# A change to a kernel

A Trainium2 kernel in raw Bass. Each change is traced through the code before it is run; then its result is given, and at the end why.

## The inputs

From the reference program:

~~~python
kernel_name = 'mk_adj_resnorm_d2_adj_128_08a8eb'
_drawn_inputs = setup_inputs
def setup_inputs(seed: int = 0):
    np.random.seed(seed)
    _w = jnp.asarray
    def _rec_inputs():
        import jax
        import jax.numpy as jnp
        _gk = jax.random.key(seed)
        x = -0.000929 + 1 * jax.random.normal(jax.random.fold_in(_gk, 1), (2708, 128), jnp.float32)
        _w = (1.0 + jnp.arange(2708, dtype=jnp.float32)) ** -0.5
        _w = _w / _w.mean()
        _pij = jnp.clip(0.00590842 * _w[:, None] * _w[None, :], 0.0, 1.0)
        _a = jax.random.uniform(jax.random.fold_in(_gk, 2), (2708, 2708)) < _pij
        _af = _a.astype(jnp.float32)
        adj = _af
        return x, adj
    x, adj = _rec_inputs()
    def _L0_gnn_setup():
        import jax, jax.numpy as jnp
        import numpy as np
        N, D = (8192, 128)
        EDGE_PROB = 0.005
        COS_EPS = 1e-08
        key = jax.random.key(seed)
        kx, ka = jax.random.split(key)
        x = jax.random.normal(kx, (N, D), dtype=jnp.float32)
        adj = (jax.random.uniform(ka, (N, N)) < EDGE_PROB).astype(jnp.float32)
        return {'t': jnp.float32(0.0), 'x': x, 'adj': adj, 'alpha': jnp.float32(0.5), 'beta': jnp.float32(1.0)}
    _L0_gnn_all = _L0_gnn_setup()
    _L0_gnn_in = {k: v for k, v in _L0_gnn_all.items() if k in ('t', 'alpha', 'beta', )}
    del _L0_gnn_all
    def _L1_gnn_setup():
        import jax, jax.numpy as jnp
        import numpy as np
        N_NODE = 4096
        N_FEA_IN = 128
        N_FEA_OUT = 128
        key = jax.random.key(seed)
        k_x, k_a, k_w, k_att = jax.random.split(key, 4)
        stdv_w = 1.0 / np.sqrt(N_FEA_OUT)
        stdv_a = 1.0 / np.sqrt(2 * N_FEA_OUT)
        X = jax.random.normal(k_x, (N_NODE, N_FEA_IN), dtype=jnp.float32)
        A = jax.random.uniform(k_a, (N_NODE, N_NODE), dtype=jnp.float32)
        W = jax.random.uniform(k_w, (N_FEA_IN, N_FEA_OUT), minval=-stdv_w, maxval=stdv_w, dtype=jnp.float32)
        a = jax.random.uniform(k_att, (1, 2 * N_FEA_OUT), minval=-stdv_a, maxval=stdv_a, dtype=jnp.float32)
        return {'X': X, 'A': A, 'W': W, 'a': a}
    _L1_gnn_all = _L1_gnn_setup()
    _L1_gnn_in = {k: v for k, v in _L1_gnn_all.items() if k in ('W', 'a', )}
    del _L1_gnn_all
    return {
        "x": x,
        "adj": adj,
        "L0_gnn_t": _L0_gnn_in["t"],
        "L0_gnn_alpha": _L0_gnn_in["alpha"],
        "L0_gnn_beta": _L0_gnn_in["beta"],
        "L1_gnn_W": _L1_gnn_in["W"],
        "L1_gnn_a": _L1_gnn_in["a"],
    }
def setup_inputs(seed=0):
    import zlib
    import numpy as np
    out = dict(_drawn_inputs(seed))
    spreads = {}
    factors = {}
    for name, (base, spread) in spreads.items():
        noise = np.random.default_rng([zlib.crc32(name.encode()), seed]).standard_normal(out[name].shape)
        drawn = base * np.exp(spread * noise) if base else spread * noise
        out[name] = jnp.asarray(drawn.astype(out[name].dtype))
    for name, factor in factors.items():
        out[name] = (out[name] * factor).astype(out[name].dtype)
    return out
~~~

## The kernel

This version passes the check below. Parts that the changes do not touch are left out, as marked.

~~~python
from contextlib import ExitStack
import concourse.bass as bass
from concourse import mybir
P = 128
N = 2708
T = 22
NP = T * P
D = 128
LAST = N - (T - 1) * P
CH = [(c * 452, min(452, N - c * 452)) for c in range(6)]
SIMC = [(0, 1024), (1024, 1024), (2048, N - 2048)]
GRP = [(g * 4, min(4, T - g * 4)) for g in range(6)]
XS = 1024.0
SLOPE = 0.01
R1N = 11286
RW = 452
LN_EXP_SET = 6
WN = 4
TINY = 2.0 ** -64
LNZ = -40.0
LN_EPS = 1e-5
COS_EPS = 1e-8
ALU = mybir.AluOpType
ACT = mybir.ActivationFunctionType
AX = mybir.AxisListType
# ... lines 26 to 29 left out
I32 = mybir.dt.int32
class Line:
    def __init__(self, sem):
        self.sem = sem
        self.n = 0
        self.items = []
        self.met = {}
    def wait(self, *marks):
        for mark in marks:
            if mark is None:
                continue
            sem, v = mark
            if self.met.get(id(sem), 0) < v:
                self.met[id(sem)] = v
                self.items.append(("wait", sem, v, None))
    def do(self, fn, *a, **k):
        self.items.append(("quiet", fn, a, k))
    def sig(self, fn, *a, **k):
        self.n += 1
        self.items.append(("sig", fn, a, k))
        return (self.sem, self.n)
    def dma(self, sem, fn, *a, **k):
        self.items.append(("dma", fn, a, (k, sem)))
    def either(self, flag, small, large):
        self.items.append(("either", flag, (small, large), self.n))
        self.n += len(large)
        return (self.sem, self.n)
    def branch(self, eng, steps, base, total):
        for i, (fn, a, k) in enumerate(steps):
            if i:
                eng.wait_ge(self.sem, base + i)
            fn(*a(), **k).then_inc(self.sem, 1 if i + 1 < len(steps) else total - i)
    def emit(self, eng):
        for kind, x, a, k in self.items:
            if kind == "wait":
                eng.wait_ge(x, a)
            elif kind == "either":
                with eng.If(x() == 0):
                    self.branch(eng, a[0], k, len(a[1]))
                with eng.Else():
                    self.branch(eng, a[1], k, len(a[1]))
            elif kind == "quiet":
                x(*a, **k)
            elif kind == "sig":
                x(*a, **k).then_inc(self.sem, 1)
            else:
                x(*a, **k[0]).then_inc(k[1], 16)
def adj_resnorm2_kernel(nc, x, adj, adjT, alpha, beta, W, a, out):
    with ExitStack() as ctx:
        def sb(name, shape, dt=F32):
            return ctx.enter_context(nc.sbuf_tensor(name, shape, dt))
        def sem(name):
            return ctx.enter_context(nc.semaphore(name))
        AT = sb("AT", [P, T, N], BF16)
        R1 = sb("R1", [P, R1N])
        X = sb("X", [P, NP])
        AO = sb("AO", [P, NP])
        XN = sb("XN", [P, NP])
        Wt = sb("Wt", [P, D])
        ident = sb("ident", [P, P])
        ac = sb("ac", [P, 2])[:, :]
        sm = sb("sm", [P, 16])
        st = sb("st", [P, 13, T])
        mx = sb("mx", [P, 2, 4])
        ln = sb("ln", [P, 2, 12])
        ring = sb("ring", [P, 6, RW])
        hb = ring[:, 0:2, 0:D]
        U = sb("U", [P, P], BF16)
        ones = sb("ones", [P, 1], BF16)
# ... lines 99 to 104 left out
        PSALL = ctx.enter_context(nc.psum_tensor("PSALL", [P, 8, 512], F32))
        X3 = X[:, :].rearrange("p (t d) -> p t d", t=T)
        AO3 = AO[:, :].rearrange("p (t d) -> p t d", t=T)
        Ab = [R1[:, s * NP:(s + 1) * NP] for s in range(3)]
        junk = R1[:, 3 * NP:3 * NP + NP // 2].bitcast(BF16)
        ET = [R1[:, 3 * NP + NP // 2 + s * 512:3 * NP + NP // 2 + (s + 1) * 512].rearrange("p (b i) -> p b i", b=4)
              for s in range(2)]
        xnh = XN[:, 0:NP // 2].bitcast(FP16)
        xnl = XN[:, NP // 2:NP].bitcast(FP16)
        xp = R1[:, 0:3 * NP // 2].bitcast(BF16).rearrange("p (t c d) -> p t c d", t=T, c=3)
# ... lines 115 to 120 left out
        XWT = R1[:, 8470:8470 + NP]
# ... lines 122 to 128 left out
        EHL = [AO[:, q * 1408:(q + 1) * 1408].bitcast(BF16) for q in range(2)]
        rest = 3 * NP + WN * P + N // 2
        tZ = [ring[:, q, :] for q in range(3)] + [R1[:, rest + q * RW:rest + (q + 1) * RW] for q in range(2)]
        tL = [ring[:, 3 + q, :] for q in range(3)]
        bcol, sig, eal, one = sm[:, 0:1], sm[:, 1:2], sm[:, 2:3], sm[:, 3:4]
        braw, araw = sm[:, 4:5], sm[:, 5:6]
        epsc = sm[:, 6:7]
        half, mhalf = sm[:, 7:8], sm[:, 8:9]
        tiny, ref, is0 = sm[:, 9:10], sm[:, 10:11], sm[:, 11:12]
        sq, nrm, rn, deg, dis, rs, rrs, scol, srow, cs, rsrt, wu, wl = (st[:, i, :] for i in range(13))
        s_pe, s_dv, s_ac, s_gp = sem("s_pe"), sem("s_dv"), sem("s_ac"), sem("s_gp")
        s_x, s_w, s_const = sem("s_x"), sem("s_w"), sem("s_const")
        s_A = [sem(f"s_A{i}") for i in range(3)]
        s_AT = sem("s_AT")
        s_ATd, s_x1, s_sd, s_sb, s_sc, s_sr, s_rt, s_ct, s_AS, s_Yd, s_Yg = (
            sem(n) for n in ("s_ATd", "s_x1", "s_sd", "s_sb", "s_sc", "s_sr", "s_rt", "s_ct", "s_AS", "s_Yd", "s_Yg"))
        s_x1b, s_xw = sem("s_x1b"), sem("s_xw")
        s_out = [sem(f"s_out{i}") for i in range(2)]
        ATd = nc.dram_tensor("ATd", (NP, N), BF16, kind="Internal").ap()
        x1d = nc.dram_tensor("x1d", (NP, D), F32, kind="Internal").ap()
        sd = nc.dram_tensor("sd", (2, NP), F32, kind="Internal").ap()
        XWd = nc.dram_tensor("XWd", (NP, D + 1), F32, kind="Internal").ap()
        RKd = nc.dram_tensor("RKd", (NP, 2), F32, kind="Internal").ap()
        Yd = nc.dram_tensor("Yd", (NP, D), F32, kind="Internal").ap()
        pe, dv, ac_, gp, sp = Line(s_pe), Line(s_dv), Line(s_ac), Line(s_gp), Line(None)
        V, S, G, TE = nc.vector, nc.scalar, nc.gpsimd, nc.tensor
        sp.dma(s_x, nc.sync.dma_start, X3, x.rearrange("(t p) d -> p t d", p=P))
        x_in = (s_x, 16)
        small = [(Wt[:, :], W), (ac, a),
                 (braw, beta.broadcast_to([P, 1])), (araw, alpha.broadcast_to([P, 1]))]
        A_in = {}
        A_free = {}
        def load_A(it):
            s = it % 3
            if it >= 3:
                sp.wait(A_free[it - 3])
            sp.dma(s_A[s], nc.sync.dma_start, Ab[s], adj[it * P:(it + 1) * P, :])
            A_in[it] = (s_A[s], 16 * (it // 3 + 1))
        load_A(0)
        for dst, src in small:
            sp.dma(s_w, nc.sync.dma_start, dst, src)
        w_in = (s_w, 16 * len(small))
        load_A(1)
        load_A(2)
        m = gp.sig(G.memset, ident[:, :], 0.0)
        gp.wait(m)
        id_ok = gp.sig(G.affine_select, out=ident[:, :], in_=ident[:, :], compare_op=ALU.not_equal, fill=1.0,
                       base=0, pattern=[[-1, P]], channel_multiplier=1)
        gp.sig(G.memset, half, 0.5)
        pc_ok = gp.sig(G.memset, mhalf, -0.5)
        gp.sig(G.memset, tiny, TINY)
        gp.sig(G.memset, ones[:, :], 1.0)
        gp.sig(G.memset, sm[:, 12:16], 0.0)
        gp.sig(G.memset, U[:, :], 1.0)
        m = gp.sig(G.iota, idx[:, 0, :].bitcast(I32), pattern=[[P, T]], base=0, channel_multiplier=1)
        gp.wait(m)
        gp.sig(G.affine_select, out=U[:, :], in_=U[:, :], compare_op=ALU.is_gt, fill=0.0,
               base=0, pattern=[[1, P]], channel_multiplier=-1)
# ... lines 187 to 190 left out
        gp.wait(m)
        cst_ok = gp.sig(G.memset, sm[32:32 + T, 14:15], 1.0)
        gp.wait(cst_ok)
        for kt in range(T):
            gp.dma(s_AT, G.dma_start, AT[:, kt, :], adjT[kt * P:(kt + 1) * P, :])
        AT_in = (s_AT, 16 * T)
        xx = AO3
        dv.wait(x_in)
        m = dv.sig(V.tensor_tensor, xx, X3, X3, ALU.mult)
        dv.wait(m)
        m = dv.sig(V.tensor_reduce, sq, xx, AX.X, ALU.add)
        gp.wait(m, pc_ok)
        m = gp.sig(G.tensor_tensor, nrm, sq, half.broadcast_to([P, T]), ALU.pow)
        dv.wait(m)
        m = dv.sig(V.tensor_scalar, nrm, nrm, COS_EPS, 1.0 / XS, ALU.max, ALU.mult)
        dv.wait(m)
        m = dv.sig(V.reciprocal, rn, nrm)
        dv.wait(m)
        xn_ok = dv.sig(V.tensor_tensor, AO3, X3, rn.unsqueeze(2).broadcast_to([P, T, D]), ALU.mult)
        pe.wait(xn_ok, id_ok)
        free = [None, None]
        split = None
        for g, (t0, nb) in enumerate(GRP):
# ... lines 214 to 221 left out
            dv.wait(h)
            split = free[b] = dv.sig(V.tensor_tensor, xnl[:, c0:c0 + w], PSALL[:, b, 0:w], xnh[:, c0:c0 + w],
                                     ALU.subtract)
        ao_free = m
        ac_.wait(w_in)
        e = ac_.sig(S.activation, eal, araw, ACT.Exp, scale=-1.0)
        dv.wait(e)
        m = dv.sig(V.tensor_scalar, eal, eal, 1.0, None, ALU.add)
        dv.wait(m)
        sig_ok = dv.sig(V.reciprocal, sig, eal)
        dv.wait(w_in)
        bc_ok = dv.sig(V.tensor_scalar, bcol, braw, 1.0 / (XS * XS), None, ALU.mult)
        ps_free = [split, split, split, split]
        pair = 0
        exp_done = {}
        sub_ao = {}
        def sim(it):
            nonlocal pair
            s = it % 3
            ac_.wait(A_in[it])
            d = ac_.sig(S.activation, junk, Ab[s], ACT.Copy, accum_out=deg[:, it:it + 1])
            if it >= 2:
                dv.wait(exp_done[it - 2])
            for c, (c0, w) in enumerate(SIMC):
                b = pair % 2
                pair += 1
                pe.wait(ps_free[b])
                for o in range(0, w, 512):
                    ww = min(512, w - o)
                    dst = PSALL[:, 2 * b + o // 512, 0:ww]
                    k = 0
                    for lh, rh in ((xnh, xnh), (xnh, xnl), (xnl, xnh)):
                        args = (dst, lh[:, it * P:(it + 1) * P], rh[:, c0 + o:c0 + o + ww])
                        kw = dict(start=(k == 0), stop=(k == 2))
                        if k == 2 and o + 512 >= w:
                            m = pe.sig(TE.matmul, *args, **kw)
                        else:
                            pe.do(TE.matmul, *args, **kw)
                        k += 1
                dv.wait(m, A_in[it], d, bc_ok)
                src = PSALL[:, 2 * b:2 * b + 2, :].rearrange("p b n -> p (b n)")[:, 0:w]
                ps_free[b] = l = dv.sig(V.tensor_tensor_reduce, out=Ab[s][:, c0:c0 + w], in0=src,
                                        in1=Ab[s][:, c0:c0 + w], scale=bcol, scalar=-3.4e38,
                                        op0=ALU.mult, op1=ALU.max, accum_out=mx[:, it % 2, c:c + 1])
            dv.wait(l)
            r = dv.sig(V.tensor_reduce, mx[:, it % 2, 3:4], mx[:, it % 2, 0:3], AX.X, ALU.max)
            dv.wait(r)
            r = dv.sig(V.tensor_scalar, mx[:, it % 2, 3:4], mx[:, it % 2, 3:4], -1.0, None, ALU.mult)
            ac_.wait(r)
            exp_done[it] = ac_.sig(S.activation, Ab[s][:, 0:N], Ab[s][:, 0:N], ACT.Exp, bias=mx[:, it % 2, 3:4],
                                   accum_out=rs[:, it:it + 1])
        pt_free = [split, split]
        et_free = [None, None]
        po_free = [None, None]
        tg = 0
        def attend(it):
            nonlocal tg
            s = it % 3
            pe.wait(exp_done[it])
            po = PSALL[:, 6 + it % 2, 0:D]
            pend = None
            def mm(t0, nb, e, ok):
                pe.wait(ok)
                if t0 == 0:
                    pe.wait(po_free[it % 2])
                for q in range(nb):
                    args = (po, ET[e][:, q, :], X3[:, t0 + q, :])
                    kw = dict(start=(t0 + q == 0), stop=(t0 + q == T - 1))
                    if q == nb - 1:
                        et_free[e] = pe.sig(TE.matmul, *args, **kw)
                    else:
                        pe.do(TE.matmul, *args, **kw)
            for t0, nb in GRP:
                b = tg % 2
                pe.wait(pt_free[b])
                for q in range(nb):
                    src = Ab[s][:, (t0 + q) * P:(t0 + q + 1) * P]
                    dst = PSALL[:, 4 + b, q * P:(q + 1) * P]
                    if q == nb - 1:
                        m = pe.sig(TE.transpose, dst, src, ident[:, :])
                    else:
                        pe.do(TE.transpose, dst, src, ident[:, :])
                if pend is not None:
                    mm(*pend)
                ev = dv if tg % 2 else ac_
                ev.wait(m, et_free[b])
                dstv = ET[b][:, 0:nb, :].rearrange("p b i -> p (b i)")
                srcv = PSALL[:, 4 + b, 0:nb * P]
                if tg % 2:
                    ok = dv.sig(V.tensor_copy, dstv, srcv)
                else:
                    ok = ac_.sig(S.activation, dstv, srcv, ACT.Copy)
                pt_free[b] = ok
                pend = (t0, nb, b, ok)
                tg += 1
            A_free[it] = m
            mm(*pend)
            att = et_free[pend[2]]
            dv.wait(exp_done[it])
            r = dv.sig(V.reciprocal, rrs[:, it:it + 1], rs[:, it:it + 1])
            dv.wait(r, att, ao_free)
            po_free[it % 2] = sub_ao[it] = dv.sig(V.scalar_tensor_tensor, AO3[:, it, :], po, rrs[:, it:it + 1],
                                                  X3[:, it, :], ALU.mult, ALU.subtract)
        sim(0)
        for it in range(T):
            if it + 1 < T:
                sim(it + 1)
            attend(it)
            if it + 3 < T:
                load_A(it + 3)
            if it == 12:
                sp.wait(AT_in)
                for q in range(2):
                    sp.dma(s_ATd, nc.sync.dma_start,
                           ATd[q * 11 * P:(q + 1) * 11 * P, :].rearrange("(t p) n -> p t n", p=P),
                           AT[:, q * 11:(q + 1) * 11, :])
        def split3(src3, dst, tmp, first, slices):
            done = []
            for (t0, nt) in slices:
                sl = src3[:, t0:t0 + nt, :]
                dv.wait(*first)
                h = dv.sig(V.tensor_copy, dst[:, t0:t0 + nt, 0, :], sl)
                dv.wait(h)
                r = dv.sig(V.tensor_tensor, sl, sl, dst[:, t0:t0 + nt, 0, :], ALU.subtract)
                dv.wait(r)
                h = dv.sig(V.tensor_copy, dst[:, t0:t0 + nt, 1, :], sl)
                dv.wait(h)
                done.append(dv.sig(V.tensor_tensor, dst[:, t0:t0 + nt, 2, :], sl, dst[:, t0:t0 + nt, 1, :],
                                   ALU.subtract))
            return done
        SL = [(0, 6), (6, 6), (12, 6), (18, 4)]
        xd3 = R1[:, 3 * NP:4 * NP].rearrange("p (t d) -> p t d", t=T)
        att_end = et_free[(tg - 1) % 2]
        dv.wait(att_end)
        m = dv.sig(V.tensor_scalar, dis, deg, 1.0, None, ALU.max)
        gp.wait(m)
        m = gp.sig(G.tensor_tensor, dis, dis, mhalf.broadcast_to([P, T]), ALU.pow)
        dv.wait(m)
        m = dv.sig(V.tensor_tensor, xd3, X3, dis.unsqueeze(2).broadcast_to([P, T, D]), ALU.mult)
        xp_ok = split3(xd3, xp, None, (m,), SL)
        bank_free = [sub_ao[T - 1]] * 8
        sq_dve = sub_ao[T - 1]
        hb_free = [None, None]
        x1_ok = {}
        def spread(it, parts_ok, bank, xp):
            mrow = P if it < T - 1 else LAST
            pe.wait(bank_free[bank])
            for jt in range(T):
                for (t0, nt), ok in zip(SL, parts_ok):
                    if jt == t0:
                        pe.wait(ok)
                args = (PSALL[0:mrow, bank, 0:3 * D], AT[:, jt, it * P:it * P + mrow],
                        xp[:, jt, :, :].rearrange("p c d -> p (c d)"))
                kw = dict(start=(jt == 0), stop=(jt == T - 1))
                if jt == T - 1:
                    m = pe.sig(TE.matmul, *args, **kw)
                else:
                    pe.do(TE.matmul, *args, **kw)
            return m, mrow, PSALL[0:mrow, bank, 0:3 * D].rearrange("p (c d) -> p d c", c=3)
        def norm(h, mrow, it, dst, ok):
            s = it % 2
            dv.wait(ok)
            b = dv.sig(V.bn_stats, ln[0:mrow, s, 0:6], h)
            dv.wait(b)
# ... lines 386 to 389 left out
            b = gp.sig(G.tensor_tensor, ln[0:mrow, s, 9:10], ln[0:mrow, s, 8:9], mhalf[0:mrow, :], ALU.pow)
            return b, (lambda: (dv.wait(b), dv.sig(V.tensor_scalar, dst, h, ln[0:mrow, s, 6:7],
                                                   ln[0:mrow, s, 9:10], ALU.subtract, ALU.mult))[1])
        pe.wait(AT_in)
        late = None
        gz = gp.sig(G.memset, hb[:, :, :], 0.0)
        def layer0_tail(it, m, mrow, view):
            s = it % 2
            hh = hb[0:mrow, s, :]
            dv.wait(m, hb_free[s], sig_ok, gz)
            r = dv.sig(V.tensor_reduce, hh, view, AX.X, ALU.add)
            bank_free[it % 4] = r
            dv.wait(r)
            r = dv.sig(V.scalar_tensor_tensor, hh, hh, dis[0:mrow, it:it + 1], X3[0:mrow, it, :],
                       ALU.mult, ALU.subtract)
            dv.wait(r)
            r = dv.sig(V.scalar_tensor_tensor, hh, AO3[0:mrow, it, :], sig[0:mrow, :], hh, ALU.mult, ALU.add)
            dv.wait(r)
            r = dv.sig(V.tensor_tensor, hh, hh, X3[0:mrow, it, :], ALU.add)
            return norm(hh, mrow, it, AO3[0:mrow, it, :], r)
        def flush(item):
            it, fin = item
            if it == T - 1:
                z = dv.sig(V.memset, AO3[:, it, :], 0.0)
                dv.wait(z)
            x1_ok[it] = hb_free[it % 2] = fin()
        for it in range(T):
# ... lines 417 to 425 left out
        p2_end = m
        sp.wait(x1_ok[T - 1])
        sp.dma(s_x1, nc.sync.dma_start, x1d.rearrange("(t p) d -> p t d", p=P), AO3)
        bfree = dict((b, x1_ok[T - 1]) for b in range(8))
        xwn_ok = srow_ok = None
        dv.wait(p2_end)
        for g, (t0, nb) in enumerate(GRP):
# ... lines 433 to 474 left out
        for which, bc, per, bank, slot in (("r", rb, srow, 6, 1), ("c", cb, scol, 7, 2)):
            for lt in range(T):
# ... lines 477 to 481 left out
                C = Cb[q]
# ... lines 483 to 552 left out
        bfree = {0: rank_ok["c"], 1: rank_ok["c"]}
        for g, (t0, nb) in enumerate(GRP):
# ... lines 555 to 594 left out
        lof, hif, bf, ff = (winf[0:1, q * T:(q + 1) * T] for q in range(4))
# ... lines 596 to 641 left out
        for c, (c0, w) in enumerate(CH):
# ... lines 643 to 650 left out
        def window(e, reg):
            def load(jt):
                reg["lo"] = e.value_load(win[0:1, jt:jt + 1], min_val=0, max_val=T)
                reg["hi"] = e.value_load(win[0:1, T + jt:T + jt + 1], min_val=0, max_val=T)
            return load
        def place(e, reg):
            def load(jt):
                reg["base"] = e.value_load(win[0:1, 2 * T + jt:2 * T + jt + 1], min_val=0, max_val=T - WN)
                reg["wide"] = e.value_load(win[0:1, 3 * T + jt:3 * T + jt + 1], min_val=0, max_val=1)
            return load
# ... lines 661 to 666 left out
            def now(*a):
                return lambda: a
            def at(part):
                return lambda reg: part[:, bass.ds(reg["base"], WN), :]
# ... lines 671 to 702 left out
        def mixed(s, b, c0, w):
            with TE.If(preg["lo"] < preg["hi"]):
                with TE.Fori(preg["lo"], preg["hi"]) as k:
                    a = AT[:, bass.ds(k, 1), c0:c0 + w].rearrange("p o j -> p (o j)")
                    for part in range(2):
                        TE.matmul(PSALL[:, b, 0:w], den_b[s][:, bass.ds(k, 1), part, :].rearrange("p o j -> p (o j)"),
                                  a, start=False, stop=False)
# ... lines 710 to 714 left out
        def tz(u):
            return tZ[u % 5][:, 0:CH[steps[u][1]][1]]
        def tl(u):
            return tL[u % 3][:, 0:CH[steps[u][1]][1]]
# ... lines 719 to 735 left out
        def scores(u):
            jt, c = steps[u]
            c0, w = CH[c]
            ac_.wait(view_ok["r"], cs_ok, z_free[u % 5])
            z = ac_.sig(S.activation, tz(u), rb[:, c0:c0 + w], ACT.Identity, bias=cs[:, jt:jt + 1])
            dv.wait(z)
            leaky_ok[u] = dv.sig(V.scalar_tensor_tensor, tz(u), tz(u), SLOPE, tz(u), ALU.mult, ALU.max)
        def quotient(u):
            gp.wait(ln_ok[u], leaky_ok[u])
            sub_ok[u] = gp.sig(G.tensor_tensor, tz(u), tz(u), tl(u), ALU.subtract)
        def expo(u):
            ac_.wait(sub_ok[u])
            exp_ok[u] = ac_.sig(S.activation, tz(u), tz(u), ACT.Exp)
        def guard(u):
            dv.wait(exp_ok[u])
            l_free[u % 3] = g_ok[u] = dv.sig(V.scalar_tensor_tensor, tz(u), tl(u), LNZ, tz(u), ALU.is_gt, ALU.mult)
# ... lines 752 to 761 left out
        LAG = 3
# ... lines 763 to 778 left out
        YT = R1[:, 0:NP]
# ... lines 780 to 784 left out
        for c, (c0, w) in enumerate(CH):
# ... lines 786 to 792 left out
        bfree = {0: yt_a, 1: yt_a}
        for g, (t0, nb) in enumerate(GRP):
# ... lines 795 to 800 left out
            bfree[b] = y3_ok = dv.sig(V.tensor_copy, Y3[:, t0:t0 + nb, :],
                                      PSALL[:, b, 0:nb * P].rearrange("p (b d) -> p b d", b=nb))
        sp.wait(y3_ok, y_end)
        sp.dma(s_Yd, nc.sync.dma_start, Yd.rearrange("(t p) d -> p t d", p=P), Y3)
        sp.dma(s_x1b, nc.sync.dma_start, AO3, x1d.rearrange("(t p) d -> p t d", p=P))
# ... lines 806 to 811 left out
        bank_free = [y3_ok] * 8
        outs = {}
        late = None
        def store(item):
            it, mrow, fin = item
            ok = fin()
            sp.wait(ok)
            sp.dma(s_out[it % 2], nc.sync.dma_start, out[it * P:it * P + mrow, :], hb[0:mrow, it % 2, :])
            outs[it] = (s_out[it % 2], 16 * (it // 2 + 1))
        for it in range(T):
            m, mrow, view = spread(it, xp_ok, it % 4, xp)
            s = it % 2
            hh = hb[0:mrow, s, :]
            dv.wait(m, outs.get(it - 2), x1b_ok)
            r = dv.sig(V.tensor_reduce, hh, view, AX.X, ALU.add)
            bank_free[it % 4] = r
# ... lines 828 to 832 left out
            late = (it, mrow, fin)
        store(late)
        sp.wait(outs[T - 1], outs[T - 2])
        sp.wait(AT_in)
        block = ctx.enter_context(nc.Block())
        @block.sync
        def _(eng):
            sp.emit(eng)
        @block.gpsimd
        def _(eng):
            gp.emit(eng)
        @block.scalar
        def _(eng):
            eng.add_instruction(mybir.InstLoadActFuncSet(act_func_set_id=LN_EXP_SET, engine=mybir.EngineType.Activation,
                                                         name=nc.get_next_instruction_name()))
            ac_.emit(eng)
        @block.vector
        def _(eng):
            dv.emit(eng)
        @block.tensor
        def _(eng):
            pe.emit(eng)
def kernel(x, adj, L0_gnn_t, L0_gnn_alpha, L0_gnn_beta, L1_gnn_W, L1_gnn_a):
# ... lines 856 to 859 left out
    x, adj = np.asarray(x), np.asarray(adj)
    xr = np.zeros((NP, D), x.dtype)
    xr[:N] = x
    ar = np.zeros((NP, NP), adj.dtype)
    ar[:N, :N] = adj
    at = np.zeros((NP, N), adj.dtype)
    at[:N] = adj.T
    arrays = {
        "x": xr, "adj": ar, "adjT": at,
        "alpha": np.asarray(L0_gnn_alpha).reshape(1, 1), "beta": np.asarray(L0_gnn_beta).reshape(1, 1),
        "W": np.ascontiguousarray(L1_gnn_W), "a": np.ascontiguousarray(np.asarray(L1_gnn_a).reshape(2, D).T),
    }
    args = [nc.dram_tensor(f"in_{k}", v.shape, mybir.dt.from_np(v.dtype), kind="ExternalInput").ap()
            for k, v in arrays.items()]
    args.append(nc.dram_tensor("out_0", (N, D), F32, kind="ExternalOutput").ap())
# ... lines 875 to 878 left out
~~~

## The check

Each version is built for the chip and then run in the instruction-level simulator with its race detector on. The run must end, and the outputs must be finite and agree with the reference within bounds. A version can fail by a data race, a semaphore race, a deadlock, NaN or inf, wrong values, a read of memory that it has not written, or a refusal by the build. The simulator fills memory that was never written with NaN and refuses most reads of bytes that still belong to an earlier tile.

## Change 1, to the kernel above

~~~diff
--- before.py
+++ after.py
@@ -8,7 +8,6 @@
 D = 128
 LAST = N - (T - 1) * P
 CH = [(c * 452, min(452, N - c * 452)) for c in range(6)]
-SIMC = [(0, 1024), (1024, 1024), (2048, N - 2048)]
 GRP = [(g * 4, min(4, T - g * 4)) for g in range(6)]
 XS = 1024.0
 SLOPE = 0.01
@@ -18,6 +17,7 @@
 WN = 4
 TINY = 2.0 ** -64
 LNZ = -40.0
+BETA_PLAIN = 16.0
 LN_EPS = 1e-5
 COS_EPS = 1e-8
 ALU = mybir.AluOpType
@@ -54,14 +54,25 @@
         self.items.append(("either", flag, (small, large), self.n))
         self.n += len(large)
         return (self.sem, self.n)
+    def fork(self, flag, since, n, other):
+        mine = self.items[since:]
+        del self.items[since:]
+        self.items.append(("fork", flag, (mine, other), self.n - n))
     def branch(self, eng, steps, base, total):
         for i, (fn, a, k) in enumerate(steps):
             if i:
                 eng.wait_ge(self.sem, base + i)
             fn(*a(), **k).then_inc(self.sem, 1 if i + 1 < len(steps) else total - i)
-    def emit(self, eng):
-        for kind, x, a, k in self.items:
-            if kind == "wait":
+    def emit(self, eng, items=None):
+        for kind, x, a, k in (self.items if items is None else items):
+            if kind == "fork":
+                with eng.If(x() == 0):
+                    self.emit(eng, a[0])
+                with eng.Else():
+                    line, last = a[1]
+                    line.emit(eng)
+                    last().then_inc(self.sem, k)
+            elif kind == "wait":
                 eng.wait_ge(x, a)
             elif kind == "either":
                 with eng.If(x() == 0):
@@ -74,7 +85,7 @@
                 x(*a, **k).then_inc(self.sem, 1)
             else:
                 x(*a, **k[0]).then_inc(k[1], 16)
-def adj_resnorm2_kernel(nc, x, adj, adjT, alpha, beta, W, a, out):
+def adj_resnorm2_kernel(nc, x, adjT, alpha, beta, W, a, out):
     with ExitStack() as ctx:
         def sb(name, shape, dt=F32):
             return ctx.enter_context(nc.sbuf_tensor(name, shape, dt))
@@ -90,7 +101,7 @@
         ac = sb("ac", [P, 2])[:, :]
         sm = sb("sm", [P, 16])
         st = sb("st", [P, 13, T])
-        mx = sb("mx", [P, 2, 4])
+        flag = sb("flag", [1, 1], I32)
         ln = sb("ln", [P, 2, 12])
         ring = sb("ring", [P, 6, RW])
         hb = ring[:, 0:2, 0:D]
@@ -105,10 +116,12 @@
         PSALL = ctx.enter_context(nc.psum_tensor("PSALL", [P, 8, 512], F32))
         X3 = X[:, :].rearrange("p (t d) -> p t d", t=T)
         AO3 = AO[:, :].rearrange("p (t d) -> p t d", t=T)
-        Ab = [R1[:, s * NP:(s + 1) * NP] for s in range(3)]
-        junk = R1[:, 3 * NP:3 * NP + NP // 2].bitcast(BF16)
-        ET = [R1[:, 3 * NP + NP // 2 + s * 512:3 * NP + NP // 2 + (s + 1) * 512].rearrange("p (b i) -> p b i", b=4)
-              for s in range(2)]
+        xh = AO[:, 0:NP // 2].bitcast(BF16).rearrange("p (t d) -> p t d", t=T)
+        xl = AO[:, NP // 2:NP].bitcast(BF16).rearrange("p (t d) -> p t d", t=T)
+        Mb = R1[:, 0:NP]
+        AOT = R1[:, 4224:4224 + NP]
+        ES = R1[:, 7040:7040 + NP]
+        Fp = [R1[:, o + q * RW:o + (q + 1) * RW].bitcast(BF16) for o in (NP, 9856) for q in range(3)]
         xnh = XN[:, 0:NP // 2].bitcast(FP16)
         xnl = XN[:, NP // 2:NP].bitcast(FP16)
         xp = R1[:, 0:3 * NP // 2].bitcast(BF16).rearrange("p (t c d) -> p t c d", t=T, c=3)
@@ -130,16 +143,16 @@
         rest = 3 * NP + WN * P + N // 2
         tZ = [ring[:, q, :] for q in range(3)] + [R1[:, rest + q * RW:rest + (q + 1) * RW] for q in range(2)]
         tL = [ring[:, 3 + q, :] for q in range(3)]
-        bcol, sig, eal, one = sm[:, 0:1], sm[:, 1:2], sm[:, 2:3], sm[:, 3:4]
+        bcol, sig, eal, mone = sm[:, 0:1], sm[:, 1:2], sm[:, 2:3], sm[:, 3:4]
         braw, araw = sm[:, 4:5], sm[:, 5:6]
         epsc = sm[:, 6:7]
         half, mhalf = sm[:, 7:8], sm[:, 8:9]
         tiny, ref, is0 = sm[:, 9:10], sm[:, 10:11], sm[:, 11:12]
+        onec, colsum = sm[:, 15:16], is0
         sq, nrm, rn, deg, dis, rs, rrs, scol, srow, cs, rsrt, wu, wl = (st[:, i, :] for i in range(13))
         s_pe, s_dv, s_ac, s_gp = sem("s_pe"), sem("s_dv"), sem("s_ac"), sem("s_gp")
         s_x, s_w, s_const = sem("s_x"), sem("s_w"), sem("s_const")
-        s_A = [sem(f"s_A{i}") for i in range(3)]
-        s_AT = sem("s_AT")
+        s_AT = [sem(f"s_AT{i}") for i in range(T)]
         s_ATd, s_x1, s_sd, s_sb, s_sc, s_sr, s_rt, s_ct, s_AS, s_Yd, s_Yg = (
             sem(n) for n in ("s_ATd", "s_x1", "s_sd", "s_sb", "s_sc", "s_sr", "s_rt", "s_ct", "s_AS", "s_Yd", "s_Yg"))
         s_x1b, s_xw = sem("s_x1b"), sem("s_xw")
@@ -156,20 +169,9 @@
         x_in = (s_x, 16)
         small = [(Wt[:, :], W), (ac, a),
                  (braw, beta.broadcast_to([P, 1])), (araw, alpha.broadcast_to([P, 1]))]
-        A_in = {}
-        A_free = {}
-        def load_A(it):
-            s = it % 3
-            if it >= 3:
-                sp.wait(A_free[it - 3])
-            sp.dma(s_A[s], nc.sync.dma_start, Ab[s], adj[it * P:(it + 1) * P, :])
-            A_in[it] = (s_A[s], 16 * (it // 3 + 1))
-        load_A(0)
         for dst, src in small:
             sp.dma(s_w, nc.sync.dma_start, dst, src)
         w_in = (s_w, 16 * len(small))
-        load_A(1)
-        load_A(2)
         m = gp.sig(G.memset, ident[:, :], 0.0)
         gp.wait(m)
         id_ok = gp.sig(G.affine_select, out=ident[:, :], in_=ident[:, :], compare_op=ALU.not_equal, fill=1.0,
@@ -178,7 +180,9 @@
         pc_ok = gp.sig(G.memset, mhalf, -0.5)
         gp.sig(G.memset, tiny, TINY)
         gp.sig(G.memset, ones[:, :], 1.0)
-        gp.sig(G.memset, sm[:, 12:16], 0.0)
+        gp.sig(G.memset, sm[:, 12:15], 0.0)
+        gp.sig(G.memset, sm[:, 3:4], -1.0)
+        gp.sig(G.memset, sm[:, 15:16], 1.0)
         gp.sig(G.memset, U[:, :], 1.0)
         m = gp.sig(G.iota, idx[:, 0, :].bitcast(I32), pattern=[[P, T]], base=0, channel_multiplier=1)
         gp.wait(m)
@@ -191,9 +195,11 @@
         gp.wait(m)
         cst_ok = gp.sig(G.memset, sm[32:32 + T, 14:15], 1.0)
         gp.wait(cst_ok)
-        for kt in range(T):
-            gp.dma(s_AT, G.dma_start, AT[:, kt, :], adjT[kt * P:(kt + 1) * P, :])
-        AT_in = (s_AT, 16 * T)
+        def load_AT(kt):
+            gp.dma(s_AT[kt], G.dma_start, AT[:, kt, :], adjT[kt * P:(kt + 1) * P, :])
+        AT_in = [(s_AT[kt], 16) for kt in range(T)]
+        for kt in range(4):
+            load_AT(kt)
         xx = AO3
         dv.wait(x_in)
         m = dv.sig(V.tensor_tensor, xx, X3, X3, ALU.mult)
@@ -201,6 +207,8 @@
         m = dv.sig(V.tensor_reduce, sq, xx, AX.X, ALU.add)
         gp.wait(m, pc_ok)
         m = gp.sig(G.tensor_tensor, nrm, sq, half.broadcast_to([P, T]), ALU.pow)
+        for kt in range(4, T):
+            load_AT(kt)
         dv.wait(m)
         m = dv.sig(V.tensor_scalar, nrm, nrm, COS_EPS, 1.0 / XS, ALU.max, ALU.mult)
         dv.wait(m)
@@ -222,7 +230,15 @@
             dv.wait(h)
             split = free[b] = dv.sig(V.tensor_tensor, xnl[:, c0:c0 + w], PSALL[:, b, 0:w], xnh[:, c0:c0 + w],
                                      ALU.subtract)
-        ao_free = m
+        ac_.wait(m)
+        h = ac_.sig(S.activation, xh, X3, ACT.Copy)
+        gp.wait(h)
+        x_ok = gp.sig(G.tensor_tensor, xl, X3, xh, ALU.subtract)
+        pe.wait(cst_ok)
+        for t in range(T):
+            m = pe.sig(TE.matmul, PSALL[:, 6, 0:1], X3[:, t, :], onec, start=(t == 0), stop=(t == T - 1))
+        dv.wait(m)
+        cs_ready = dv.sig(V.tensor_copy, colsum, PSALL[:, 6, 0:1])
         ac_.wait(w_in)
         e = ac_.sig(S.activation, eal, araw, ACT.Exp, scale=-1.0)
         dv.wait(e)
@@ -231,110 +247,156 @@
         sig_ok = dv.sig(V.reciprocal, sig, eal)
         dv.wait(w_in)
         bc_ok = dv.sig(V.tensor_scalar, bcol, braw, 1.0 / (XS * XS), None, ALU.mult)
-        ps_free = [split, split, split, split]
-        pair = 0
-        exp_done = {}
-        sub_ao = {}
-        def sim(it):
-            nonlocal pair
-            s = it % 3
-            ac_.wait(A_in[it])
-            d = ac_.sig(S.activation, junk, Ab[s], ACT.Copy, accum_out=deg[:, it:it + 1])
-            if it >= 2:
-                dv.wait(exp_done[it - 2])
-            for c, (c0, w) in enumerate(SIMC):
-                b = pair % 2
-                pair += 1
-                pe.wait(ps_free[b])
-                for o in range(0, w, 512):
-                    ww = min(512, w - o)
-                    dst = PSALL[:, 2 * b + o // 512, 0:ww]
-                    k = 0
-                    for lh, rh in ((xnh, xnh), (xnh, xnl), (xnl, xnh)):
-                        args = (dst, lh[:, it * P:(it + 1) * P], rh[:, c0 + o:c0 + o + ww])
-                        kw = dict(start=(k == 0), stop=(k == 2))
-                        if k == 2 and o + 512 >= w:
-                            m = pe.sig(TE.matmul, *args, **kw)
-                        else:
-                            pe.do(TE.matmul, *args, **kw)
-                        k += 1
-                dv.wait(m, A_in[it], d, bc_ok)
-                src = PSALL[:, 2 * b:2 * b + 2, :].rearrange("p b n -> p (b n)")[:, 0:w]
-                ps_free[b] = l = dv.sig(V.tensor_tensor_reduce, out=Ab[s][:, c0:c0 + w], in0=src,
-                                        in1=Ab[s][:, c0:c0 + w], scale=bcol, scalar=-3.4e38,
-                                        op0=ALU.mult, op1=ALU.max, accum_out=mx[:, it % 2, c:c + 1])
-            dv.wait(l)
-            r = dv.sig(V.tensor_reduce, mx[:, it % 2, 3:4], mx[:, it % 2, 0:3], AX.X, ALU.max)
-            dv.wait(r)
-            r = dv.sig(V.tensor_scalar, mx[:, it % 2, 3:4], mx[:, it % 2, 3:4], -1.0, None, ALU.mult)
-            ac_.wait(r)
-            exp_done[it] = ac_.sig(S.activation, Ab[s][:, 0:N], Ab[s][:, 0:N], ACT.Exp, bias=mx[:, it % 2, 3:4],
-                                   accum_out=rs[:, it:it + 1])
-        pt_free = [split, split]
-        et_free = [None, None]
-        po_free = [None, None]
-        tg = 0
-        def attend(it):
-            nonlocal tg
-            s = it % 3
-            pe.wait(exp_done[it])
-            po = PSALL[:, 6 + it % 2, 0:D]
-            pend = None
-            def mm(t0, nb, e, ok):
-                pe.wait(ok)
-                if t0 == 0:
-                    pe.wait(po_free[it % 2])
-                for q in range(nb):
-                    args = (po, ET[e][:, q, :], X3[:, t0 + q, :])
-                    kw = dict(start=(t0 + q == 0), stop=(t0 + q == T - 1))
-                    if q == nb - 1:
-                        et_free[e] = pe.sig(TE.matmul, *args, **kw)
-                    else:
-                        pe.do(TE.matmul, *args, **kw)
-            for t0, nb in GRP:
-                b = tg % 2
-                pe.wait(pt_free[b])
-                for q in range(nb):
-                    src = Ab[s][:, (t0 + q) * P:(t0 + q + 1) * P]
-                    dst = PSALL[:, 4 + b, q * P:(q + 1) * P]
-                    if q == nb - 1:
-                        m = pe.sig(TE.transpose, dst, src, ident[:, :])
-                    else:
-                        pe.do(TE.transpose, dst, src, ident[:, :])
-                if pend is not None:
-                    mm(*pend)
-                ev = dv if tg % 2 else ac_
-                ev.wait(m, et_free[b])
-                dstv = ET[b][:, 0:nb, :].rearrange("p b i -> p (b i)")
-                srcv = PSALL[:, 4 + b, 0:nb * P]
-                if tg % 2:
-                    ok = dv.sig(V.tensor_copy, dstv, srcv)
+        m = dv.sig(V.tensor_tensor, eal[0:1, :], braw[0:1, :], braw[0:1, :], ALU.mult)
+        dv.wait(m)
+        m = dv.sig(V.tensor_scalar, eal[0:1, :], eal[0:1, :], BETA_PLAIN ** 2, None, ALU.is_gt)
+        dv.wait(m)
+        flag_ok = dv.sig(V.tensor_copy, flag[:, :], eal[0:1, :])
+        def attention(pe, dv, ac_, gp, shifted):
+            zf, ff, bf = [None] * 6, [None] * 6, {6: cs_ready, 7: cs_ready}
+            u = 0
+            unit = [(jt, c) for jt in range(T) for c in range(len(CH))]
+            def logits(jt, c, b):
+                rows = P if jt < T - 1 else LAST
+                c0, w = CH[c]
+                pe.wait(split, bf[b])
+                for k, (lh, rh) in enumerate(((xnh, xnh), (xnh, xnl), (xnl, xnh))):
+                    args = (PSALL[0:rows, b, 0:w], lh[:, jt * P:jt * P + rows], rh[:, c0:c0 + w])
+                    m = (pe.sig if k == 2 else pe.do)(TE.matmul, *args, start=(k == 0), stop=(k == 2))
+                return m, rows, c0, w
+            if shifted:
+                for u, (jt, c) in enumerate(unit):
+                    b = 6 + u % 2
+                    m, rows, c0, w = logits(jt, c, b)
+                    z = ring[0:rows, u % 6, 0:w]
+                    M = Mb[0:rows, c0:c0 + w]
+                    dv.wait(m, AT_in[jt], bc_ok, zf[u % 6])
+                    bf[b] = m = dv.sig(V.scalar_tensor_tensor, z, PSALL[0:rows, b, 0:w], bcol[0:rows, :],
+                                       AT[0:rows, jt, c0:c0 + w], ALU.mult, ALU.mult)
+                    dv.wait(m)
+                    zf[u % 6] = m = dv.sig(V.tensor_copy, M, z) if jt == 0 else \
+                        dv.sig(V.tensor_tensor, M, M, z, ALU.max)
+                    dv.wait(m)
+                o, dg = R1[:, NP:NP + P], R1[:, NP + P:NP + 2 * P]
+                o_ok = gp.sig(G.memset, o, 1.0)
+                for t in range(T):
+                    cols = P if t < T - 1 else LAST
+                    M = Mb[:, t * P:t * P + cols]
+                    pe.wait(m, id_ok, o_ok)
+                    m = pe.sig(TE.transpose, PSALL[0:cols, 6, 0:P], M, ident[:, :])
+                    dv.wait(m, id_ok)
+                    m = dv.sig(V.tensor_reduce, eal[0:cols, :], PSALL[0:cols, 6, 0:P], AX.X, ALU.max)
+                    dv.wait(m)
+                    m = dv.sig(V.tensor_scalar, dg[0:cols, :], ident[0:cols, :], eal[0:cols, :], None, ALU.mult)
+                    pe.wait(m)
+                    m = pe.sig(TE.matmul, PSALL[:, 7, 0:cols], o[0:cols, :], dg[0:cols, 0:cols], start=True, stop=True)
+                    dv.wait(m)
+                    m = dv.sig(V.tensor_copy, M, PSALL[:, 7, 0:cols])
+                ff = [m] * 6
+                bf = {6: m, 7: m}
+            e_ok, f_ok, s_ok = {}, {}, {}
+            es_free = None
+            def expo(u):
+                nonlocal es_free
+                jt, c = unit[u]
+                b = 6 + u % 2
+                m, rows, c0, w = logits(jt, c, b)
+                z = ring[0:rows, u % 6, 0:w]
+                a = AT[0:rows, jt, c0:c0 + w]
+                dv.wait(m, AT_in[jt], bc_ok, zf[u % 6], s_ok.get(u - 6))
+                if shifted:
+                    bf[b] = m = dv.sig(V.scalar_tensor_tensor, z, PSALL[0:rows, b, 0:w], bcol[0:rows, :], a,
+                                       ALU.mult, ALU.mult)
+                    dv.wait(m)
+                    m = dv.sig(V.tensor_tensor, z, z, Mb[0:rows, c0:c0 + w], ALU.subtract)
+                    ac_.wait(m)
+                    e = ac_.sig(S.activation, z, z, ACT.Exp)
                 else:
-                    ok = ac_.sig(S.activation, dstv, srcv, ACT.Copy)
-                pt_free[b] = ok
-                pend = (t0, nb, b, ok)
-                tg += 1
-            A_free[it] = m
-            mm(*pend)
-            att = et_free[pend[2]]
-            dv.wait(exp_done[it])
-            r = dv.sig(V.reciprocal, rrs[:, it:it + 1], rs[:, it:it + 1])
-            dv.wait(r, att, ao_free)
-            po_free[it % 2] = sub_ao[it] = dv.sig(V.scalar_tensor_tensor, AO3[:, it, :], po, rrs[:, it:it + 1],
-                                                  X3[:, it, :], ALU.mult, ALU.subtract)
-        sim(0)
-        for it in range(T):
-            if it + 1 < T:
-                sim(it + 1)
-            attend(it)
-            if it + 3 < T:
-                load_A(it + 3)
-            if it == 12:
-                sp.wait(AT_in)
-                for q in range(2):
-                    sp.dma(s_ATd, nc.sync.dma_start,
-                           ATd[q * 11 * P:(q + 1) * 11 * P, :].rearrange("(t p) n -> p t n", p=P),
-                           AT[:, q * 11:(q + 1) * 11, :])
+                    bf[b] = m = dv.sig(V.tensor_tensor, z, PSALL[0:rows, b, 0:w], a, ALU.mult)
+                    ac_.wait(m, bc_ok)
+                    e = ac_.sig(S.activation, z, z, ACT.Exp, scale=bcol[0:rows, :])
+                ac_.wait(e, ff[u % 6])
+                fh = Fp[u % 6][0:rows, 0:w]
+                if shifted:
+                    h = ac_.sig(S.activation, fh, z, ACT.Copy)
+                else:
+                    ac_.wait(cst_ok)
+                    h = ac_.sig(S.activation, fh, z, ACT.Identity, bias=mone[0:rows, :])
+                e_ok[u] = h
+                gp.wait(e)
+                S_ = ES[0:rows, c0:c0 + w]
+                s_ok[u] = gp.sig(G.tensor_copy, S_, z) if jt == 0 else gp.sig(G.tensor_tensor, S_, S_, z, ALU.add)
+            def low(u):
+                jt, c = unit[u]
+                rows, w = (P if jt < T - 1 else LAST), CH[c][1]
+                z, F = ring[0:rows, u % 6, 0:w], Fp[u % 6]
+                dv.wait(e_ok[u])
+                if shifted:
+                    f = dv.sig(V.tensor_tensor, F[0:rows, RW:RW + w], z, F[0:rows, 0:w], ALU.subtract)
+                else:
+                    f = dv.sig(V.scalar_tensor_tensor, F[0:rows, RW:RW + w], z, 1.0, F[0:rows, 0:w],
+                               ALU.subtract, ALU.subtract)
+                f_ok[u] = zf[u % 6] = f
+            def gather(u):
+                jt, c = unit[u]
+                rows, w = (P if jt < T - 1 else LAST), CH[c][1]
+                F = Fp[u % 6]
+                pe.wait(f_ok[u], x_ok)
+                for k, (xx, o) in enumerate(((xh, 0), (xl, 0), (xh, RW))):
+                    m = (pe.sig if k == 2 else pe.do)(TE.matmul, PSALL[:, c, 0:w], xx[0:rows, jt, :],
+                                                      F[0:rows, o:o + w], start=(jt == 0 and k == 0),
+                                                      stop=(jt == T - 1 and k == 2))
+                ff[u % 6] = m
+                return m
+            n = len(unit)
+            for u in range(n + 3):
+                if u < n:
+                    expo(u)
+                if 0 <= u - 1 < n:
+                    low(u - 1)
+                if u >= 3:
+                    m = gather(u - 3)
+            for c, (c0, w) in enumerate(CH):
+                ev = dv if c % 2 else ac_
+                ev.wait(m, cs_ready)
+                dst, src = AOT[:, c0:c0 + w], PSALL[:, c, 0:w]
+                if c % 2 and shifted:
+                    t_d = dv.sig(V.tensor_copy, dst, src)
+                elif c % 2:
+                    t_d = dv.sig(V.tensor_scalar, dst, src, colsum, None, ALU.add)
+                elif shifted:
+                    t_a = ac_.sig(S.activation, dst, src, ACT.Copy)
+                else:
+                    t_a = ac_.sig(S.activation, dst, src, ACT.Identity, bias=colsum)
+            return m, t_a, t_d, s_ok[n - 1], bf
+        def beta_flag(e, reg):
+            def load():
+                reg["beta"] = e.value_load(flag[0:1, 0:1], min_val=0, max_val=1)
+            return load
+        main_lines, engines = (pe, dv, ac_, gp), (TE, V, S, G)
+        regs = ({}, {}, {}, {})
+        marks = []
+        for line, e, reg in zip(main_lines, engines, regs):
+            line.wait(flag_ok)
+            line.do(beta_flag(e, reg))
+            marks.append((len(line.items), line.n))
+        other = tuple(Line(sem(f"s_{q}2")) for q in ("pe", "dv", "ac", "gp"))
+        attention(*other, True)
+        ends = [(o.sem, o.n) for o in other]
+        for o in other:
+            o.wait(*ends)
+        att_end, t_a, t_d, es_ok, sim_free = attention(*main_lines, False)
+        last_steps = (lambda: TE.matmul(PSALL[0:1, 6, 0:1], onec, onec, start=True, stop=True),
+                      lambda: V.memset(eal[:, :], 0.0),
+                      lambda: S.activation(st[:, 6, 0:1], ident[:, 0:1], ACT.Copy),
+                      lambda: G.memset(st[:, 6, 1:2], 0.0))
+        for line, reg, (since, n), o, last in zip(main_lines, regs, marks, other, last_steps):
+            line.fork((lambda reg: lambda: reg["beta"])(reg), since, n, (o, last))
+        all_free = [(line.sem, line.n) for line in main_lines]
+        sp.wait(*AT_in)
+        for q in range(2):
+            sp.dma(s_ATd, nc.sync.dma_start, ATd[q * 11 * P:(q + 1) * 11 * P, :].rearrange("(t p) n -> p t n", p=P),
+                   AT[:, q * 11:(q + 1) * 11, :])
         def split3(src3, dst, tmp, first, slices):
             done = []
             for (t0, nt) in slices:
@@ -351,16 +413,53 @@
             return done
         SL = [(0, 6), (6, 6), (12, 6), (18, 4)]
         xd3 = R1[:, 3 * NP:4 * NP].rearrange("p (t d) -> p t d", t=T)
-        att_end = et_free[(tg - 1) % 2]
-        dv.wait(att_end)
+        z_ok = gp.sig(G.memset, AOT[:, N:NP], 0.0)
+        pe.wait(*all_free)
+        dv.wait(*all_free)
+        for t in range(T):
+            rows = P if t < T - 1 else LAST
+            m = pe.sig(TE.matmul, PSALL[0:rows, 6, t:t + 1], ES[:, t * P:t * P + rows], onec, start=True, stop=True)
+        z1 = dv.sig(V.memset, rs, 1.0)
+        z2 = dv.sig(V.memset, deg, 0.0)
+        dv.wait(m, z1, z2)
+        rd = [dv.sig(V.tensor_copy, rs[:, 0:T - 1], PSALL[:, 6, 0:T - 1]),
+              dv.sig(V.tensor_copy, rs[0:LAST, T - 1:T], PSALL[0:LAST, 6, T - 1:T])]
+        dv.wait(*rd)
+        rs_ok = dv.sig(V.reciprocal, rrs, rs)
+        pe.wait(cst_ok, *AT_in)
+        for t in range(T):
+            rows = P if t < T - 1 else LAST
+            for jt in range(T):
+                args = (PSALL[0:rows, 7, t:t + 1], AT[:, jt, t * P:t * P + rows], ones[:, :])
+                m = (pe.sig if jt == T - 1 else pe.do)(TE.matmul, *args, start=(jt == 0), stop=(jt == T - 1))
+        dv.wait(m)
+        rd = [dv.sig(V.tensor_copy, deg[:, 0:T - 1], PSALL[:, 7, 0:T - 1]),
+              dv.sig(V.tensor_copy, deg[0:LAST, T - 1:T], PSALL[0:LAST, 7, T - 1:T])]
+        dv.wait(*rd)
         m = dv.sig(V.tensor_scalar, dis, deg, 1.0, None, ALU.max)
         gp.wait(m)
         m = gp.sig(G.tensor_tensor, dis, dis, mhalf.broadcast_to([P, T]), ALU.pow)
         dv.wait(m)
         m = dv.sig(V.tensor_tensor, xd3, X3, dis.unsqueeze(2).broadcast_to([P, T, D]), ALU.mult)
+        bfree = {0: t_a, 1: t_d}
+        ao_marks = []
+        def attn_rows():
+            for g, (t0, nb) in enumerate(GRP):
+                b = g % 2
+                pe.wait(bfree[b], z_ok, t_a, t_d)
+                for q in range(nb):
+                    m = pe.sig(TE.transpose, PSALL[:, b, q * P:(q + 1) * P], AOT[:, (t0 + q) * P:(t0 + q + 1) * P],
+                               ident[:, :])
+                sl = AO3[:, t0:t0 + nb, :]
+                dv.wait(m, rs_ok)
+                bfree[b] = m = dv.sig(V.tensor_tensor, sl, PSALL[:, b, 0:nb * P].rearrange("p (b d) -> p b d", b=nb),
+                                      rrs[:, t0:t0 + nb].unsqueeze(2).broadcast_to([P, nb, D]), ALU.mult)
+                dv.wait(m)
+                ao_ok = dv.sig(V.tensor_tensor, sl, sl, X3[:, t0:t0 + nb, :], ALU.subtract)
+            return ao_ok
         xp_ok = split3(xd3, xp, None, (m,), SL)
-        bank_free = [sub_ao[T - 1]] * 8
-        sq_dve = sub_ao[T - 1]
+        ao_ok = attn_rows()
+        bank_free = [ao_ok] * 8
         hb_free = [None, None]
         x1_ok = {}
         def spread(it, parts_ok, bank, xp):
@@ -390,13 +489,13 @@
             b = gp.sig(G.tensor_tensor, ln[0:mrow, s, 9:10], ln[0:mrow, s, 8:9], mhalf[0:mrow, :], ALU.pow)
             return b, (lambda: (dv.wait(b), dv.sig(V.tensor_scalar, dst, h, ln[0:mrow, s, 6:7],
                                                    ln[0:mrow, s, 9:10], ALU.subtract, ALU.mult))[1])
-        pe.wait(AT_in)
+        pe.wait(*AT_in)
         late = None
         gz = gp.sig(G.memset, hb[:, :, :], 0.0)
         def layer0_tail(it, m, mrow, view):
             s = it % 2
             hh = hb[0:mrow, s, :]
-            dv.wait(m, hb_free[s], sig_ok, gz)
+            dv.wait(m, hb_free[s], sig_ok, gz, ao_ok)
             r = dv.sig(V.tensor_reduce, hh, view, AX.X, ALU.add)
             bank_free[it % 4] = r
             dv.wait(r)
@@ -833,7 +932,7 @@
             late = (it, mrow, fin)
         store(late)
         sp.wait(outs[T - 1], outs[T - 2])
-        sp.wait(AT_in)
+        sp.wait(*AT_in)
         block = ctx.enter_context(nc.Block())
         @block.sync
         def _(eng):
@@ -860,12 +959,10 @@
     x, adj = np.asarray(x), np.asarray(adj)
     xr = np.zeros((NP, D), x.dtype)
     xr[:N] = x
-    ar = np.zeros((NP, NP), adj.dtype)
-    ar[:N, :N] = adj
     at = np.zeros((NP, N), adj.dtype)
     at[:N] = adj.T
     arrays = {
-        "x": xr, "adj": ar, "adjT": at,
+        "x": xr, "adjT": at,
         "alpha": np.asarray(L0_gnn_alpha).reshape(1, 1), "beta": np.asarray(L0_gnn_beta).reshape(1, 1),
         "W": np.ascontiguousarray(L1_gnn_W), "a": np.ascontiguousarray(np.asarray(L1_gnn_a).reshape(2, D).T),
     }
~~~

### Trace

1. Hunks in order.
 - Constants: `SIMC` goes, `BETA_PLAIN = 16.0` comes.
 - `Line`: `fork` added, `emit` takes an item list.
 - Signature: `adj` dropped.
 - SBUF: `mx` goes, `flag` [1,1] int32 comes.
 - Views: `Ab`, `junk`, `ET` replaced by `xh`, `xl` (over AO) and `Mb`, `AOT`, `ES`, `Fp` (over R1).
 - `sm`: col 3 becomes `mone`, col 11 also `colsum`, col 15 `onec`.
 - Semaphores: `s_A` gone, `s_AT` becomes 22 semaphores, four `s_*2` added.
 - Loads: adj loads gone; adjT loads split 4 + 18.
 - Prologue: x split, column sum (bank 6), flag.
 - `sim`/`attend` replaced by `attention`, emitted twice, with a fork.
 - Row sums (bank 6), degrees (bank 7), `attn_rows` (banks 0, 1), new waits.
 - Host: `adj` dropped.

2. R1 map in fp32 columns. `Mb` is 0..2816, `Fp[0..2]` 2816..4172, `AOT` 4224..7040, `ES` 7040..9856, `Fp[3..5]` 9856..11212; R1N is 11286. No overlap inside attention, except `o, dg` at 2816..3072, used in the shifted pass before its `Fp` writes. Each `Fp` has 904 bf16: high at 0..452, low at 452..904. SBUF loses 32 bytes and gains 4 before padding, so space is unaffected in substance.

3. Prologue. Does `xh` overwrite AO while it is still read? `ac_.wait(m)` takes the mark that formerly was `ao_free = m`, the gate that freed AO. `gp.wait(h)` orders `xl` after `xh`. The column sum contracts nodes, giving [128,1] in bank 6; split used banks 0 and 1. `onec` and `mone` are memset before `cst_ok`, for which `pe.wait(cst_ok)` and `ac_.wait(cst_ok)` wait. Padded x rows are zero on the host.

4. Flag. `eal[0:1]` is rewritten after `V.reciprocal, sig, eal` with no wait on `sig_ok`. Is that a race? It is a write after a read by an earlier instruction of the same engine. The Trainium skill's PSUM page says that the engine's queue is strict FIFO, and its vector page warns about read-after-write; here the later write goes behind a start gap and an intervening `bcol` instruction, so its write cannot overtake a one-element read. The read-after-write pairs all have `dv.wait(m)`. For beta 1.0, 1 > 256 is false, so flag is 0. All four engines wait `flag_ok` before `value_load`, and none of its inputs waits for anything behind that wait.

5. Fork on the run path. `x() == 0` emits the plain items, so counts on `s_pe`, `s_dv`, `s_ac`, `s_gp` advance as recorded. The shifted items sit on separate semaphores and do not run. The else branch ends with `last().then_inc(self.sem, k)`: k is 264 on PE, 267 on vector and scalar, 132 on gpsimd. Does an increment of 267 build? This stays a residual risk. The shifted operands have legal shapes: the transpose goes to [cols,128], and `o[0:cols,:]` with `dg[0:cols,0:cols]` gives [128,cols].

6. Plain loop, 132 units, u%6 equal to c, banks 6 and 7 alternating.
 - u=0: PE waits `split` and `cs_ready`, writes bank 6, 128x452. Vector multiplies by AT after `AT_in[0]` into ring 0. Scalar exponentiates with `scale=bcol`, then writes E-1 to Fp 0. Gpsimd copies E to ES.
 - u=3: `gather(0)` waits `f_ok[0], x_ok`, writes bank 0 with start.
 - u=6: ring 0 is rewritten after `zf[0]` (low of 0, which waited `e_ok[0]`) and `s_ok.get(0)`. Scalar waits `ff[0]`, set at iteration 3, before rewriting Fp 0. The low half follows through `e_ok`.
 - u=131: jt 21, 20 rows, 448 columns; `gather(131)` has stop and contracts 20 rows.

7. Does ES accumulate without a wait? Unit 6 reads S_ written by unit 0 on gpsimd, whose cores run apart. `gp.wait(e)` waits for an exp behind a vector instruction that waited `s_ok.get(u - 6)`; the chain closes it, and the partitions are core-local as well.

8. Deadlock? PE order is logits(u), gather(u-3). logits(u) needs only the evacuation of u-2. Vector order is product(u), low(u-1); product(u) needs ES of u-6. Scalar at u needs gather(u-6), emitted at iteration u-3. Every dependence points back in each queue.

9. Banks and collisions. Gathers use 0..5 while vector reads 6 or 7. Banks 0..5 accumulate 22x3 matmuls each, with one start per bank. Evacuation waits the last gather; vector takes odd banks, scalar even. PE then waits `all_free` before touching 6 again.

10. After the fork. PE writes 22 single columns to bank 6, each `start=True`: clearing written-bits leaves data, so earlier columns survive. Degrees use 22 successive groups in bank 7, each finished before the next start clears the bits. Vector reads bank 6 after the last column. `rs` is memset to 1 and `deg` to 0 under `dv.wait(m, z1, z2)`, so the 108 padding rows of tile 21 are defined. AT rows past 2708 are zero.

11. Overwrites. `xd3` (8448..11264) covers part of ES and Fp 3..5: it comes after the degree mark, and PE had read ES before that. `xp` (0..4224) covers Mb and Fp 0..2 after `all_free`, and stops exactly where AOT begins. `z_ok` defines AOT columns 2708..2816, which no chunk writes. `gz` clears ring slots 0 and 1 on gpsimd after the `dis` instruction, whose input waited `all_free` on vector.

12. `attn_rows` writes AO3 over `xh`, `xl`: vector has `all_free`, so gathers are done. Groups 0 and 1 take banks 0 and 1 after `t_a, t_d`; group 2 waits the evacuation of group 0, group 5 (two tiles) that of group 3. `layer0_tail` waits `ao_ok`, and `bank_free` is `ao_ok`, the last vector mark.

13. Values. AT holds adj transposed, so z[j,i] is the logit of row i; the sum over j gives the row sum. The output is colsum plus x times (E-1), over rs, minus x: the same softmax without the maximum, safe for |beta| up to 16. The low-by-low product, around 2^-18, is dropped.

14. Removed waits: `A_in` and `A_free` went with their buffers; `AT_in` is unpacked or indexed at every printed use, and the ATd store waits all 22. Whether left-out lines use `one` or a zero in `sm` col 15 cannot be seen.

15. Weighing. No race, starvation or undefined read follows from the printed lines. The riskiest new access is the ring and Fp reuse at u=6, closed by `dv.wait(..., zf[u % 6], s_ok.get(u - 6))` and `ac_.wait(e, ff[u % 6])`. The large increment in the unexecuted branch remains a smaller doubt. The forecast is that the version will pass.

Verdict before the run: it passes the check (chance of passing: 77 in 100).

### Result

The version failed with a data race.

~~~text
RaceCondition: Single-core race (core 0)
WRITE(sm) without proper synchronization with prior op READ(sm) which is DVE instruction #20, but this WRITE is only synchronized with DVE instructions through #19.
Prior Instruction I-4274 : DVE Reciprocal wait:S[s_dv]>=19 out=[dt.float32@sm_set+1:[[16, 128], [1, 1]]] in=[dt.float32@sm_set+2:[[16, 128], [1, 1]]]  update:S[s_dv]++1
Current Instruction I-4277 : DVE TensorTensor out=[dt.float32@sm_set+2:[[16, 1], [1, 1]]] in=[dt.float32@sm_set+4:[[16, 1], [1, 1]], dt.float32@sm_set+4:[[16, 1], [1, 1]]] op=AluOpType.mult  update:S[s_dv]++1
~~~

## Trying a fix

The message names two vector instructions on `sm` column 2, which is `eal`. The prior one, I-4274, is `sig_ok = dv.sig(V.reciprocal, sig, eal)`: it waits for `s_dv` at 19 and is instruction 20, so `sig_ok` is count 20. The current one, I-4277, is the `braw` by `braw` product that change 1 added with output `eal[0:1, :]`. It carries no new wait, so it is ordered only through instruction 19. Step 4 saw this missing wait and excused it by queue order and the `bcol` instruction between them; neither is a completion wait. A repair has to put `sig_ok` before the product. Waiting there keeps the scratch column and the flag arithmetic. The later `eal` steps of the flag wait for their predecessors, and no other printed reuse on the run path shows the same slip.

~~~diff
--- before.py
+++ after.py
@@ -248,4 +248,5 @@
         dv.wait(w_in)
         bc_ok = dv.sig(V.tensor_scalar, bcol, braw, 1.0 / (XS * XS), None, ALU.mult)
+        dv.wait(sig_ok)
         m = dv.sig(V.tensor_tensor, eal[0:1, :], braw[0:1, :], braw[0:1, :], ALU.mult)
         dv.wait(m)
~~~

The wait for count 20 orders the product behind the reciprocal's read of `eal`. It points back in the same queue and signals nothing, so no count moves and no deadlock arises. The ring, `Fp`, `ES` and PSUM reuses that follow have waits on recount. What remains is whatever the early stop hid: the fork and its large increments, `colsum` sharing a column with `is0`, and left-out readers of `sm` or R1. Passing is more likely than not. Chance of passing: 77 in 100.

The patched version passed the check.

The run confirms that one wait removes the only race that the check finds on the path taken at beta 1.0; the patched version was not run on a chip. The sentence that a repair "has to put `sig_ok` before the product" was too strict: a scratch column with no pending reader would remove this conflict as well. It cures the fault and leaves change 1 whole. It gives up only the freedom of the product to start before the reciprocal completes; `bcol` stays ahead of the wait. The shifted branch, with its large increments, is not executed at beta 1.0, so the run does not prove it.

## Why change 1 failed

The rule that decides the case comes from the message: a VectorE write needs a wait or an explicit drain to order it after an earlier read of the same bytes, even when that read is also on VectorE. Program order between the two vector instructions is not accepted. Before the change no printed line rewrote `eal` after the reciprocal, so no printed write had to be ordered behind the reciprocal's read.

Chip effect is not run. The Trainium skill calls VectorE strict FIFO, and a read of one element per partition with `bcol` in between makes harm unlikely. Its measured hazard is a read after a write.

The trace in hindsight. Step 4 went wrong. It reached the exact pair: "`eal[0:1]` is rewritten after `V.reciprocal, sig, eal` with no wait on `sig_ok`". It closed it with "its write cannot overtake a one-element read". That answered what hardware would probably do, while the check includes a race detector that asks for a wait or an explicit drain.

The printed code showed the gap: the next printed wait that names `sig_ok` is in `layer0_tail`, far later, and the `dv.wait(w_in)` in between concerns only a DMA.

Step 15's "No race" falls with step 4. The increment doubt in step 5 did not stop the build, since simulation began; the patched version keeps those lines and passed. That branch, at beta 1.0, is not run.

To carry over. When a change reuses a scratch column in raw Bass, list its last readers and check that waits order the new writer behind the completion of each reader, including readers on the same vector queue. The wait may name the reader's own count, a later count of that semaphore, or the mark of an instruction that itself waited for the reader. Queue order between two vector instructions does not satisfy this race detector.
